# A change to a kernel

A Trainium2 kernel in raw Bass. Each change is traced through the code before it is run; then its result is given, and at the end why.

## The inputs

From the reference program:

~~~python
kernel_name = 'mk_gnn_preln_d4_gnn_r32_41b06c'
~~~

The reference program's inputs, by name, type and shape:

~~~text
x: float32 [3125, 96]
src: int32 [103125]
dst: int32 [103125]
edge_attr_64: float32 [103125, 64]
edge_weight: float32 [103125]
L1_gnn_W_e: float32 [256, 96]
L1_gnn_b_e: float32 [96]
L1_gnn_W_n: float32 [256, 96]
L1_gnn_b_n: float32 [96]
L2_gnn_W1: float32 [96, 96]
L2_gnn_b1: float32 [96]
L2_gnn_W2: float32 [96, 96]
L2_gnn_b2: float32 [96]
L2_gnn_gn1_w: float32 [96]
L2_gnn_gn1_b: float32 [96]
L2_gnn_gn1_a: float32 [96]
L2_gnn_gn2_w: float32 [96]
L2_gnn_gn2_b: float32 [96]
L2_gnn_gn2_a: float32 [96]
L3_gnn_W1: float32 [96, 96]
L3_gnn_b1: float32 [96]
L3_gnn_W2: float32 [96, 96]
L3_gnn_b2: float32 [96]
~~~

## The kernel

This version passes the check below. Parts that the changes do not touch are left out, as marked.

~~~python
from contextlib import ExitStack
import concourse.bass as bass
from concourse import mybir
F32, F16, BF16 = mybir.dt.float32, mybir.dt.float16, mybir.dt.bfloat16
I32, I16 = mybir.dt.int32, mybir.dt.int16
ALU = mybir.AluOpType
ACT = mybir.ActivationFunctionType
AX = mybir.AxisListType
P = 128
N, D, E, DE = 3125, 96, 103125, 64
NT = -(-N // P)
NP = NT * P
# ... lines 13 to 15 left out
WIN = 8
NW = NP // WIN
WPT = P // WIN
WC = WIN * NT
CH = 4
FEW = CH - 1
GW = 4
NG = NW // GW
GT = 2 * (GW - 1) + CH
FRONT = 2 * (GW - 1)
SE = 6
NS = 135
LONG = 4
NL = -(-NS // LONG)
TS = NS * SE
TAIL = -(-E // P) - (NS - 1) * SE
QW = 32
NO_NODE = 4000
H0 = 450
TCLAMP = -(-E // P)
ETC = TCLAMP + 16
ETB = TCLAMP + CH
ETK = FRONT + TCLAMP + GT + 2
# ... lines 39 to 42 left out
PARTS = 3
# ... lines 44 to 47 left out
RING = 5
EVAC0 = 7
TG = ((0, 7), (7, 13), (13, 19), (19, 25))
# ... lines 51 to 55 left out
SQ = 3
SPARE = range(13, 18)
class Scope:
    def __init__(self, nc, ctx, stage):
        self.nc, self.ctx, self.stage = nc, ctx, stage
    def sb(self, name, shape, dt):
        return self.ctx.enter_context(self.nc.sbuf_tensor(f"{self.stage}_{name}", shape, dt))
    def ps(self, name, shape, dt=F32):
        return self.ctx.enter_context(self.nc.psum_tensor(f"{self.stage}_{name}", shape, dt))
# ... lines 65 to 73 left out
def edge_ranges(nc, src_cols, dst_cols, dst_rows, w_cols, tab_d, tabs_d, base_d, row_d, pair_d, key, smod, weight, unscale, CT):
    with ExitStack() as ctx:
# ... lines 76 to 84 left out
        ident = m.sb("ident", [P, P], F32)
# ... lines 86 to 114 left out
        s_made = m.sem("constants_made")
# ... lines 116 to 131 left out
        def _(sp):
# ... lines 133 to 135 left out
            sp.wait_ge(s_made, 5)
# ... lines 137 to 147 left out
        def _(pool):
            small = dict(allow_small_or_imprecise_dtypes=True)
            nc.gpsimd.iota(colno[:, :], pattern=[[1, P]], base=0, channel_multiplier=0, **small).then_inc(s_made, 1)
            nc.gpsimd.iota(rowno[:, :], pattern=[[0, P]], base=0, channel_multiplier=1, **small).then_inc(s_made, 1)
            nc.gpsimd.memset(key[:, :], NOCOL).then_inc(s_made, 1)
            nc.gpsimd.memset(smod[:, :], 0.0).then_inc(s_made, 1)
            nc.gpsimd.memset(weight[:, :], 0.0).then_inc(s_made, 1)
            nc.gpsimd.iota(up[:, :], pattern=[[1, ET]], base=1, channel_multiplier=0, **small).then_inc(s_made, 1)
            nc.gpsimd.iota(down[:, :], pattern=[[-1, ET]], base=ET, channel_multiplier=0, **small).then_inc(s_made, 1)
            nc.gpsimd.iota(low[:, :], pattern=[[WIN, GW]], base=0, channel_multiplier=GW * WIN, **small).then_inc(s_made, 1)
            nc.gpsimd.iota(high[:, :], pattern=[[WIN, GW]], base=WIN, channel_multiplier=GW * WIN, **small).then_inc(s_made, 1)
            nc.gpsimd.iota(shift[:, :], pattern=[[2, GW]], base=0, channel_multiplier=0, **small).then_inc(s_made, 1)
            pool.wait_ge(s_part, 1)
            nc.gpsimd.tensor_tensor(rest, weight[:, :], pair[:, 1, :, 0], ALU.subtract).then_inc(s_rest, 1)
        @block.scalar
        def _(act):
            def twice(a, column):
                nc.scalar.activation(pair[:, a, :, :], column.unsqueeze(2).to_broadcast([P, ETK, 2]), ACT.Copy).then_inc(s_part, 1)
# ... lines 166 to 174 left out
        def _(pe):
# ... lines 176 to 182 left out
            pe.transpose(wide[0:1, 0:P], largest[:, :], ident[:, :]).then_inc(s_wide, 1)
# ... lines 184 to 186 left out
        def _(dve):
            do = Chain(dve, s_v)
            dve.wait_ge(s_made, 2)
            do(nc.vector.tensor_tensor(ident[:, :], rowno[:, :], colno[:, :], ALU.is_equal))
# ... lines 191 to 193 left out
            nc.vector.tensor_tensor(spread[:, 0, :, :], ident[:, :].unsqueeze(1).to_broadcast([P, EG, P]),
                                    least[:, :].unsqueeze(2).to_broadcast([P, EG, P]), ALU.mult).then_inc(s_diag, 1)
            do(nc.vector.tensor_reduce(most[:, :], rowsI[:, :, :], AX.X, ALU.max))
            do(nc.vector.tensor_scalar(most[:, :], most[:, :], float(N - 1), None, ALU.min))
            nc.vector.tensor_tensor(spread[:, 1, :, :], ident[:, :].unsqueeze(1).to_broadcast([P, EG, P]),
                                    most[:, :].unsqueeze(2).to_broadcast([P, EG, P]), ALU.mult).then_inc(s_diag, 1)
# ... lines 200 to 206 left out
            dve.wait_ge(s_made, 4)
            do(nc.vector.tensor_scalar(tileI, srcI[:, :], 7, None, ALU.logical_shift_right))
            do(nc.vector.tensor_scalar(srcI[:, :], srcI[:, :], P - 1, None, ALU.bitwise_and))
            do(nc.vector.scalar_tensor_tensor(key[:, edges], dstI[:, :], float(NT), tileI, ALU.mult, ALU.add))
            do(nc.vector.tensor_scalar(key[:, edges], key[:, edges], 0.5, None, ALU.mult))
# ... lines 212 to 224 left out
            dve.wait_ge(s_made, 10)
# ... lines 226 to 236 left out
            do(nc.vector.scalar_tensor_tensor(begin[:, :], r1[:, :], -1.0, shift[:, :], ALU.mult, ALU.subtract))
# ... lines 238 to 242 left out
            do(nc.vector.tensor_tensor(begin[:, :], group[:, 1:GW + 1], shift[:, :], ALU.subtract))
            do(nc.vector.tensor_reduce(group[:, GW + 1:], begin[:, :], AX.X, ALU.max))
            do(nc.vector.scalar_tensor_tensor(begin[:, 0:1], group[:, GW + 1:], float(-FEW), group[:, 0:1],
                                              ALU.add, ALU.is_gt))
            do(nc.vector.scalar_tensor_tensor(group[:, GW + 1:], group[:, GW + 1:], float(-CH), group[:, 0:1],
# ... lines 248 to 255 left out
            do(nc.vector.scalar_tensor_tensor(top[:, :], top[:, :], float(N - 1), base[:, :], ALU.min, ALU.subtract))
# ... lines 257 to 259 left out
            whole, odd = NS // LONG, NS % LONG
            for row, add, of in ((0, 0.0, base), (1, 1.0, spanI)):
                nc.vector.tensor_scalar(stepI[:, 0:whole, row, :], of[:, 0:whole * LONG].rearrange("p (e i) -> p e i", i=LONG),
                                        add, None, ALU.add).then_inc(s_tables, 1)
                nc.vector.tensor_scalar(stepI[:, whole, row, 0:odd], of[:, whole * LONG:],
                                        add, None, ALU.add).then_inc(s_tables, 1)
def build_matrices(nc, tab_d, pair_d, key, smod, weight, unscale, CT, indeg, spare, C_d, W_d):
    NCOL = 3
    HALF = WC // 2
    with ExitStack() as ctx:
        m = Scope(nc, ctx, "build")
        tab = m.sb("tab", [1, NG + 1, GW + 2], I16)
        colsM = m.sb("colsM", [P, HALF, 2], F16)
        colsS = m.sb("colsS", [P, P // 2, 2], F16)
# ... lines 274 to 293 stand in the diff
        s_ready = m.sem("identity_made")
        s_taken = m.sem("waits_taken")
        s_tab = m.sem("table_loaded")
        s_cols = m.sem("target_columns_made")
        s_sw = m.sem("source_columns_loaded")
        s_hot = m.sem("source_onehots")
        s_made = m.sem("target_onehots")
        s_built = m.sem("window_built")
        s_evac = m.sem("window_out")
        s_xstep = m.sem("more_columns_made")
# ... lines 304 to 307 left out
        s_cst = [m.sem(f"C_stored{b}") for b in range(2)]
        s_wst = [m.sem(f"W_stored{r}") for r in range(4)]
        block = ctx.enter_context(nc.Block())
        def group_range(eng, regs, g):
            eng.load(regs, tab[0:1, bass.ds(g, 1), :])
            why = "edge_ranges clamps the tables"
            first = nc.s_assert_within(eng.snap(regs[0]), 0, FRONT + TCLAMP, skip_runtime_bounds_check_because=why)
            ends = [nc.s_assert_within(eng.snap(regs[1 + i]), 1, FRONT + TCLAMP + 1,
                                       skip_runtime_bounds_check_because=why) for i in range(GW)]
            return first, ends
        def group_over(eng, reg, g):
            eng.load([reg], tab[0:1, bass.ds(g, 1), GW + 1:GW + 2])
            return nc.s_assert_within(eng.snap(reg), 0, 2, skip_runtime_bounds_check_because="two flags")
        @block.gpsimd
        def _(pool):
            small = dict(allow_small_or_imprecise_dtypes=True)
            nc.gpsimd.iota(colsM[:, :, :].rearrange("p a b -> p (a b)"), pattern=[[1, WC]], base=0,
                           channel_multiplier=0, **small).then_inc(s_const, 1)
            nc.gpsimd.iota(colsS[:, :, :].rearrange("p a b -> p (a b)"), pattern=[[1, P]], base=0,
                           channel_multiplier=0, **small).then_inc(s_const, 1)
            nc.gpsimd.iota(rowh, pattern=[[0, P]], base=0, channel_multiplier=1, **small).then_inc(s_const, 1)
            nc.gpsimd.iota(bases[:, 1, :], pattern=[[HALF, GW]], base=-GW * HALF, channel_multiplier=0,
                           **small).then_inc(s_const, 1)
            nc.gpsimd.memset(stride[:, :], float(GW * HALF)).then_inc(s_const, 1)
            pool.wait_ge(s_const, 5)
            pool.wait_ge(s_tab, 16)
            reg = pool.alloc_register("pool_bound")
            def columns(b, g):
                pool.load([reg], tab[0:1, bass.ds(g, 1), 0:1])
# ... lines 337 to 349 stand in the diff
                        key[:, bass.ds(t + 2 * odd, 2 * CH)].rearrange("p (i c) -> p i c", c=CH).unsqueeze(3).to_broadcast([P, 2, CH, 2]),
                        at.unsqueeze(2).unsqueeze(3).to_broadcast([P, 2, CH, 2]), ALU.subtract).then_inc(s_cols, 1)
                pool.wait_ge(s_cols, n + 3)
                pool.sem_inc(s_taken, 1)
            with pool.Fori(0, NG // 2) as pair:
                columns(0, pair * 2)
                columns(1, pair * 2 + 1)
            columns(0, NG)
        @block.sync
        def _(sp):
            sp.dma_start(tab[:, :, :], tab_d[0:NG + 1, :].rearrange("(o q) b -> o q b", o=1)).then_inc(s_tab, 16)
            reg = sp.alloc_register("sp_bound")
            def columns(b, g):
                sp.load([reg], tab[0:1, bass.ds(g, 1), 0:1])
                t = nc.s_assert_within(sp.snap(reg), 0, FRONT + TCLAMP,
                                       skip_runtime_bounds_check_because="edge_ranges clamps the tables")
                sp.dma_start(sw[:, b, :, :, :].rearrange("p a t z -> p a (t z)"),
                             pair_d[:, :, bass.ds(t * 2, 2 * GT)]).then_inc(s_sw, 16)
            def store(j, b):
                for u in range(WPT):
# ... lines 370 to 376 stand in the diff
                            columns(u // GW % 2, g + 2)
                    sp.wait_ge(s_evac, j * (2 * WPT) + 2 * u + 2 + EVAC0)
# ... lines 379 to 385 stand in the diff
            columns(1, 1)
            with sp.Fori(0, NT // 2) as pair:
                store(pair * 2, 0)
                store(pair * 2 + 1, 1)
            store(NT - 1, 0)
            for b in range(2):
                sp.wait_ge(s_cst[b], 16 * (NT // 2 + 1 - b) + 1)
            for r in range(4):
                sp.wait_ge(s_wst[r], 16 * (NW // 4) + 1)
        @block.vector
        def _(dve):
            dve.wait_ge(s_const, 5)
            nc.vector.tensor_tensor(ident[:, :], rowh, colsS[:, :, :].rearrange("p a b -> p (a b)"), ALU.is_equal).then_inc(s_ready, 1)
            nc.vector.tensor_scalar(colsM[:, :, :], colsM[:, :, :], 0.5, None, ALU.mult).then_inc(s_ready, 1)
            dve.wait_ge(s_ready, 2)
            dve.wait_ge(s_tab, 16)
            regs = [dve.alloc_register(f"dve_bound{r}") for r in range(GW + 2)]
            over = dve.alloc_register("dve_over")
            more = dve.alloc_register("dve_more")
            dve.reg_mov(more, 0)
# ... lines 406 to 439 stand in the diff
                dve.wait_ge(s_xstep, n + 3)
                nc.vector.tensor_tensor(Mx[:, :], colsM[:, :, :].rearrange("p a b -> p (a b)"),
                                        kx[:, :].to_broadcast([P, WC]), ALU.is_equal).then_inc(s_xstep, 1)
                nc.vector.tensor_tensor(restx[:, 0:1], weight[:, bass.ds(t, 1)], wx[:, 0:1], ALU.subtract).then_inc(s_xstep, 1)
                dve.wait_ge(s_xstep, n + 5)
                nc.vector.tensor_copy(wx[:, 1:2], restx[:, 0:1]).then_inc(s_xstep, 1)
                dve.wait_ge(s_xstep, n + 6)
# ... lines 447 to 477 stand in the diff
            for b in range(2):
                pe.sem_inc(s_cst[b], 1)
            for r in range(4):
                pe.sem_inc(s_wst[r], 1)
            pe.wait_ge(s_tab, 16)
            pe.wait_ge(s_ready, 2)
            regs = [pe.alloc_register(f"pe_bound{r}") for r in range(GW + 2)]
            over = pe.alloc_register("pe_over")
            more = pe.alloc_register("pe_more")
            pe.reg_mov(more, 0)
            def products(b, i, tiles):
                for u in tiles:
# ... lines 490 to 496 stand in the diff
            def more_products(i):
                for part in range(PARTS):
                    out = win[:, i, 0:WC] if part == 0 else win[:, i, WC:2 * WC]
                    mm = pe.matmul(out, Sx[:, part, :], Mx[:, :], start=False, stop=False, skip_group_check=True)
                return mm
            def turn(j, b):
                pe.wait_ge(s_ct, j * len(TG) + len(TG))
# ... lines 504 to 519 stand in the diff
                        with pe.If(past > 1):
                            first, ends = group_range(pe, regs, g)
                            with pe.If(ends[i] > first + (2 * i + CH)):
                                with pe.Fori(first + (2 * i + CH), ends[i], 1):
                                    pe.reg_add(more, more, 1)
                                    pe.wait_ge(s_xmade, pe.snap(more))
                                    more_products(i).then_inc(s_xused, 1)
                        products(q % 2, i, range(FEW - 1, FEW)).then_inc(s_built, 1)
                        if before and q == 0 and i == 1:
                            turn(j - 1, 1 - b)
            node_tile(0, 0, False)
            with pe.Fori(0, NT // 4) as four:
                for u in range(4):
                    node_tile(four * 4 + 1 + u, (1 + u) % 2, True)
            turn(NT - 1, 0)
        @block.scalar
        def _(act):
            act.preload_act_table(ACT.Copy)
            def turned(j, g):
                first, end = TG[g]
                act.wait_ge(s_tp, j * len(TG) + g + 1)
                nc.scalar.activation(CT[:, bass.ds(j, 1), first * P:end * P],
                                     tp[:, g, 0:end - first, :].rearrange("p k d -> p (k d)").unsqueeze(1), ACT.Copy,
                                     accum_out=indeg[:, bass.ds(j * len(TG) + g, 1)]).then_inc(s_ct, 1)
# ... lines 544 to 551 stand in the diff
                    nc.scalar.activation(Wwin[:, u % 4, :], win[:, u % 4, WC:2 * WC], ACT.Copy,
                                         scale=unscale[:, :]).then_inc(s_evac, 1)
                    if before and u in (3, 5, 7, 9):
                        turned(j - 1, (u - 3) // 2)
            act.wait_ge(s_ready, 2)
            node_tile(0, 0, False)
            with act.Fori(0, NT // 2) as pair:
                node_tile(pair * 2 + 1, 1, True)
                node_tile(pair * 2 + 2, 0, True)
            for g in range(len(TG)):
                turned(NT - 1, g)
def layernorm_relu(nc, do, act_do, x, out, stat, scratch, eps=LN_EPS):
# ... lines 564 to 566 left out
    do(nc.vector.tensor_tensor(out, x, mean.unsqueeze(2).to_broadcast([P, NT, D]), ALU.subtract))
# ... lines 568 to 572 left out
    do(nc.vector.scalar_tensor_tensor(out, out, 0.0, rstd.unsqueeze(2).to_broadcast([P, NT, D]), ALU.max, ALU.mult))
def propagate(nc, x_in, x, CT, indeg, src_cols, We, be, Wn, bn, ident, first, P_d, Q_d):
# ... lines 575 to 578 left out
    with ExitStack() as ctx:
# ... lines 580 to 582 left out
        U = m.sb("U", [P, 2, NT, 2, D], F16)
        one = m.sb("one", [P, 1], F16)
# ... lines 585 to 601 left out
        tp = m.ps("tp", [P, 512])
        deg = tp
# ... lines 604 to 630 left out
        def _(sp):
            sp.dma_start(x[:, :, :], x_in.rearrange("(k p) f -> p k f", p=P)).then_inc(s_x, 16)
            for i, (w, b) in enumerate(((We, be), (Wn, bn))):
                sp.dma_start(Wt[:, 0, i * D:(i + 1) * D], w[0:D, :]).then_inc(s_w, 16)
                sp.dma_start(Wt[:, 1, i * D:(i + 1) * D], w[D:2 * D, :]).then_inc(s_w, 16)
                sp.dma_start(bias[:, i * D:(i + 1) * D],
                             b.rearrange("(o f) -> o f", o=1).to_broadcast([P, D])).then_inc(s_w, 16)
            sp.dma_start(first[:, :], src_cols[:, 0:SE]).then_inc(s_w, 16)
# ... lines 639 to 649 left out
        def _(pool):
            small = dict(allow_small_or_imprecise_dtypes=True)
            nc.gpsimd.iota(ident[:, :], pattern=[[1, P]], base=0, channel_multiplier=0, **small).then_inc(s_c, 1)
            nc.gpsimd.iota(rowno[:, :], pattern=[[0, 1]], base=0, channel_multiplier=1, **small).then_inc(s_c, 1)
        @block.vector
        def _(dve):
# ... lines 656 to 663 left out
            do(nc.vector.tensor_scalar(ident[:, :], ident[:, :], rowno[:, :], None, ALU.is_equal))
# ... lines 665 to 676 left out
            do(nc.vector.tensor_tensor(g[:, :, :], h[:, :, :], gd[:, :].unsqueeze(2).to_broadcast([P, NT, D]), ALU.mult))
# ... lines 678 to 680 left out
            do(nc.vector.tensor_tensor(h[:, :, :], h[:, :, :], U[:, 0, :, 0, :], ALU.subtract))
# ... lines 682 to 687 left out
            def moments(q):
# ... lines 689 to 692 left out
                do(nc.vector.tensor_tensor(g[:, t, :], x[:, t, :], mean[:, t].unsqueeze(2).to_broadcast([P, 5, D]), ALU.subtract))
# ... lines 694 to 697 left out
            def normal(q):
# ... lines 699 to 701 left out
                do(nc.vector.scalar_tensor_tensor(g[:, t, :], g[:, t, :], 0.0, rstd[:, t].unsqueeze(2).to_broadcast([P, 5, D]),
# ... lines 703 to 731 left out
            def step(nxt, at, n):
                for k in range(NT):
# ... lines 734 to 737 left out
                    nc.vector.tensor_tensor(d[:, k % RING, :], v[:, k % RING, :], U[:, nxt, k, 0, :], ALU.subtract).then_inc(s_d, 1)
# ... lines 739 to 744 left out
        def _(act):
# ... lines 746 to 758 left out
            def last_step():
                for k in range(STEPS):
# ... lines 761 to 765 left out
                    if 0 <= t < NT:
                        act.wait_ge(s_tp, t + 1)
                        nc.scalar.activation(hT[:, t % 2, :], tp[0:D, 0:P], ACT.Copy).then_inc(s_hT, 1)
# ... lines 769 to 792 left out
        def _(pe):
# ... lines 794 to 796 left out
            for k in range(NT):
                for t in range(NT):
                    mm = pe.matmul(deg[:, k:k + 1], CT[:, t, k * P:(k + 1) * P], one[:, :],
                                   start=(t == 0), stop=(t == NT - 1))
            mm.then_inc(s_deg, 1)
            def node_tile(cur, k, n):
                pe.wait_ge(s_lo, n + k + 1)
                pe.wait_ge(s_s, n + k + 1)
                for t in range(NT):
                    if k == 0:
                        pe.wait_ge(s_u, n + t + 1)
                    mm = pe.matmul(acc[:, k % RING, 0:2 * D], CT[:, t, k * P:(k + 1) * P],
                                   U[:, cur, t, :, :].rearrange("p a f -> p (a f)"),
                                   start=(t == 0), stop=(t == NT - 1))
                mm.then_inc(s_acc, 1)
# ... lines 812 to 814 left out
            def last_step(cur):
                for k in range(NT + PROD):
# ... lines 817 to 819 left out
                    if 0 <= t < NT:
# ... lines 821 to 823 left out
                        pe.transpose(tp[0:D, 0:P], g[:, t, :], ident[:, :]).then_inc(s_tp, 1)
# ... lines 825 to 838 left out
def gated_edges(nc, src_cols, dst_cols, w_cols, attr, We, Wn, tabs_d, base_d, row_d, P_d, Q_d, ident, first_srcs, x, wdeg):
    D2 = 2 * D
    DK = DE + QW
    DG = D + 2
    with ExitStack() as ctx:
        m = Scope(nc, ctx, "layer1")
        aggT = m.sb("aggT", [DG, NP], F32)
# ... lines 846 to 854 left out
        strides = m.sb("strides", [P, NP // QW + 1], F32)
# ... lines 856 to 869 left out
        G = m.sb("G", [P, 2, SE, DG], F32)
# ... lines 871 to 883 left out
        s_taken = m.sem("waits_taken")
# ... lines 885 to 910 left out
        def step_ranges(eng, reg):
            return nc.s_assert_within(eng.snap(reg), 1, NP // QW, skip_runtime_bounds_check_because=why)
        def four_steps(eng, bases, counts, turn):
            eng.load(bases + counts, tab[0:1, bass.ds(turn, 1), :])
        def keep_three(eng, past, regs):
            for a, b in zip(past, regs[LONG - 3:]):
# ... lines 917 to 919 left out
        def past(b, v):
            return nc.s_assert_within(b + v * QW, 0, N - 1, skip_runtime_bounds_check_because=why)
        @block.sync
        def _(sp):
            bases = [sp.alloc_register(f"sp_base{r}") for r in range(LONG)]
# ... lines 925 to 938 left out
            def loads(j, s):
                two = slice(2 * j, 2 * j + 2)
                edges = bass.ds(s * (SE * P), 2 * SE * P)
                sp.wait_ge(s_z, s + 2)
                sp.sem_inc(s_taken, 1)
                sp.dma_start(rows[DE:DK, two, :].rearrange("p i e -> p (i e)"),
                             row_d[:, edges].to_broadcast([QW, 2 * SE * P])).then_inc(s_pair[j], 16)
                sp.dma_start(left[0:DE, two, :].rearrange("p i e -> p (i e)"), attr[:, edges]).then_inc(s_pair[j], 16)
                for i in range(2 * j, 2 * j + 2):
                    sp.dma_start(right[DE:DK, i, :], Q_d[bass.ds(step_base(sp, bases[i]), QW), :]).then_inc(s_pair[j], 16)
            def more_loads(base, count):
                b = step_base(sp, base)
                n = step_ranges(sp, count)
                with sp.If(n > 1):
                    with sp.Fori(1, n, 1) as v:
                        sp.wait_ge(s_xz, sp.snap(more) + 1)
                        sp.sem_inc(s_taken, 1)
                        sp.reg_add(more, more, 1)
                        sp.dma_start(rightx[DE:DK, :], Q_d[bass.ds(past(b, v), QW), :]).then_inc(s_xQ, 16)
            four_steps(sp, bases, counts, 0)
            loads(0, 0)
            with sp.Fori(0, NL - 1) as four:
                loads(1, four * LONG + 2)
                for i in range(2):
                    more_loads(bases[i], counts[i])
# ... lines 964 to 974 left out
        def _(pool):
# ... lines 976 to 978 left out
            nc.gpsimd.iota(strides[:, :], pattern=[[QW, NP // QW + 1]], base=0, channel_multiplier=0, **small).then_inc(s_c, 1)
            for s in range(NS):
# ... lines 981 to 985 left out
                for u in range(tiles(s)):
                    at_u = first_srcs[:, u:u + 1] if s == 0 else srcs[:, s * SE + u:s * SE + u + 1]
                    nc.gpsimd.indirect_dma_start(
                        R[:, i, u, :], None, P_d,
                        bass.IndirectOffsetOnAxis(ap=at_u, axis=0)).then_inc(s_R[i], 16)
        @block.vector
        def _(dve):
            do = Chain(dve, s_v)
            bases = [dve.alloc_register(f"dve_base{r}") for r in range(LONG)]
# ... lines 995 to 1001 left out
            def turned(i, s, turn):
                if i % 2 == 0:
                    dve.wait_ge(s_pair[i // 2], turn * 64 + 64)
                nc.vector.tensor_scalar(left[DE:DK, i, :], rows[DE:DK, i, :], offs[DE:DK, bass.ds(s, 1)], None,
                                        ALU.is_equal).then_inc(s_hT, 1)
            def more_turned(i, s, count):
                n = step_ranges(dve, count)
                with dve.If(n > 1):
                    with dve.Fori(1, n, 1) as v:
# ... lines 1011 to 1015 left out
                        nc.vector.tensor_scalar(leftx[DE:DK, :], rows[DE:DK, i, :], offx[DE:DK, :], None,
                                                ALU.is_equal).then_inc(s_xT, 1)
                    dve.wait_ge(s_xz, dve.snap(more_t) + 1)
                    dve.sem_inc(s_taken, 1)
            def onehots(h, s):
                nc.vector.tensor_copy(G[:, h, :, D:D + 1], ew[:, bass.ds(s * SE, SE)].unsqueeze(2))
                nc.vector.tensor_tensor(hot[:, h, :, :], slots[:, :].unsqueeze(1).to_broadcast([P, SE, QW]),
                                        near[:, bass.ds(s * SE, SE)].unsqueeze(2).to_broadcast([P, SE, QW]),
                                        ALU.is_equal)
# ... lines 1025 to 1029 left out
            def logs(h, i, s):
# ... lines 1031 to 1034 left out
                nc.vector.scalar_tensor_tensor(z[:, h, 0:n, 0:D], R[:, i, 0:n, 0:D], 0.0, y[:, h, 0:n, 0:D],
                                               ALU.min, ALU.subtract).then_inc(s_ms, 1)
# ... lines 1037 to 1044 left out
            def accumulate(h, s, base, count):
# ... lines 1046 to 1051 left out
                first = (s + 2) * SE
                if not isinstance(s, int):
                    first = nc.s_assert_within(first, 0, TS + SE,
                                               skip_runtime_bounds_check_because="one range before the first step")
                with dve.If(n > 1):
                    with dve.Fori(1, n, 1) as v:
                        dve.reg_add(more_a, more_a, 1)
                        nc.vector.tensor_tensor(nearx[:, :], near[:, bass.ds(first, SE)],
                                                strides[:, bass.ds(v, 1)].to_broadcast([P, SE]), ALU.subtract).then_inc(s_xnear, 1)
                        dve.wait_ge(s_xnear, dve.snap(more_a))
                        nc.vector.tensor_tensor(hotx[:, :, :], slots[:, :].unsqueeze(1).to_broadcast([P, SE, QW]),
                                                nearx[:, :].unsqueeze(2).to_broadcast([P, SE, QW]),
                                                ALU.is_equal).then_inc(s_xhot, 1)
# ... lines 1065 to 1068 left out
                        dve.sem_inc(s_taken, 1)
# ... lines 1070 to 1168 left out
        def _(pe):
# ... lines 1170 to 1176 left out
            bases = [pe.alloc_register(f"pe_base{r}") for r in range(LONG)]
# ... lines 1178 to 1188 left out
            def sums(i, s, turn, count):
# ... lines 1190 to 1200 left out
                with pe.If(n > 1):
                    with pe.Fori(1, n, 1):
# ... lines 1203 to 1205 left out
                        for u in range(last + 1):
                            mm = pe.matmul(out[u], leftx[:, u * P:(u + 1) * P], rightx[:, :], start=False, stop=False,
                                           skip_group_check=True)
                        mm.then_inc(s_xz, 1)
# ... lines 1210 to 1212 left out
            def aggregate(h, s, count):
# ... lines 1214 to 1217 left out
                for u in range(last + 1):
                    mm = pe.matmul(acc[h][0:DG, 0:QW], G[:, h, u, :], hot[:, h, u, :], start=(u == 0), stop=(u == last))
                mm.then_inc(s_seg, 1)
                with pe.If(n > 1):
                    with pe.Fori(1, n, 1):
                        pe.reg_add(more_s, more_s, 1)
                        pe.wait_ge(s_xhot, pe.snap(more_s))
                        for u in range(last + 1):
                            mm = pe.matmul(acc[h][0:DG, 0:QW], G[:, h, u, :], hotx[:, u, :], start=(u == 0),
                                           stop=(u == last))
                        mm.then_inc(s_xseg, 1)
# ... lines 1229 to 1244 left out
            for k in range(NT):
                q = k // 5
                mm = pe.transpose(turn[q // 3][:, q % 3, k % 5 * DG:(k % 5 + 1) * DG], aggT[:, k * P:(k + 1) * P],
                                  ident[0:DG, 0:DG])
                if k % 5 == 4:
                    mm.then_inc(s_turn, 1)
# ... lines 1251 to 1270 left out
def residual_gcn(nc, x, ident, C_d, layers):
    slots, last = turn_plan()
    halves = (range(0, NT // 2), range(NT // 2, NT))
    with ExitStack() as ctx:
# ... lines 1275 to 1296 left out
        tp = m.ps("tp", [P, 512])
# ... lines 1298 to 1330 left out
        def _(sp):
            for i, (w, b, gw, gb, ga) in enumerate(layers):
                sp.dma_start(W[:, i, :], w).then_inc(s_par, 16)
                for q, vct in enumerate((b, gw, gb, ga)):
                    sp.dma_start(vec[:, i, q, :], vct.rearrange("(o f) -> o f", o=1).to_broadcast([P, D])).then_inc(s_par, 16)
# ... lines 1336 to 1355 left out
        def _(dve):
# ... lines 1357 to 1362 left out
            def centre(q):
# ... lines 1364 to 1366 left out
                nc.vector.tensor_tensor(h[:, t, :], x[:, t, :], mean_x[:, t].unsqueeze(2).to_broadcast([P, 5, D]),
                                        ALU.subtract).then_inc(s_xc, 1)
# ... lines 1369 to 1380 left out
            def low(i, q):
                t = piece(q)
                dve.wait_ge(s_hi, 5 * i + q + 1)
                nc.vector.tensor_tensor(U[:, t, 1, :], h[:, t, :], U[:, t, 0, :], ALU.subtract).then_inc(s_U, 1)
# ... lines 1385 to 1417 left out
            def shifted(i):
# ... lines 1419 to 1421 left out
                nc.vector.tensor_tensor(cv[:, 0, :], cv[:, 0, :], mid, ALU.subtract).then_inc(s_cv0, 1)
# ... lines 1423 to 1492 left out
        def _(act):
# ... lines 1494 to 1508 left out
            def turned(i, n):
# ... lines 1510 to 1512 left out
                nc.scalar.activation(hT[:, n % 2, :], tp[0:D, 0:P], ACT.Copy).then_inc(s_hT, 1)
# ... lines 1514 to 1552 left out
        def _(pe):
# ... lines 1554 to 1556 left out
            def turn(i, n):
# ... lines 1558 to 1560 left out
                pe.transpose(tp[0:D, 0:P], agg[:, n % AB, :], ident[:, :]).then_inc(s_tp, 1)
# ... lines 1562 to 1569 left out
            for i in range(NL):
# ... lines 1571 to 1576 left out
                for j in range(FIRST):
                    for k in range(20, NT):
                        mm = product(j, k)
                    mm.then_inc(s_acc, 1)
                if i == 0:
                    pe.wait_ge(s_W, 2)
                for n in range(FIRST, NT):
                    for half in range(2):
# ... lines 1585 to 1593 left out
                        if half == 0:
                            if i == 0:
                                for q, (first, end) in enumerate(CG):
                                    if n == first:
                                        pe.wait_ge(s_C[q], 16 * (end - first))
                            pe.wait_ge(s_agg, i * NT + n - FIRST + 1)
                        for k in halves[half]:
                            mm = product(n, k)
                    mm.then_inc(s_acc, 1)
# ... lines 1603 to 1609 left out
                for n, rows in ((NT - 2, P), (NT - 1, LAST)):
# ... lines 1611 to 1614 left out
                    mm = pe.matmul(tot[:, D:2 * D], ones[0:rows, :], sq[0:rows, n % SQ, :], start=False, stop=(n == NT - 1),
                                   skip_group_check=True)
                mm.then_inc(s_tot, 1)
# ... lines 1618 to 1629 left out
def weighted_gcn(nc, x, W_d, wdeg, layers, out):
    RW = 9
    RT = 3
# ... lines 1633 to 1637 left out
    with ExitStack() as ctx:
# ... lines 1639 to 1642 left out
        V = m.sb("V", [P, NL, NT, D], F32)
        ident = m.sb("ident", [P, P], F32)
# ... lines 1645 to 1651 left out
        part = m.sb("part", [P, 2, D], F32)
        ex = m.sb("ex", [P, 5, D], F32)
        tp = m.ps("tp", [P, 4, 512])
# ... lines 1655 to 1683 left out
        def _(sp):
            for i, (w, b) in enumerate(layers):
                sp.dma_start(W[:, i, :], w).then_inc(s_par, 16)
                sp.dma_start(bias[:, i, :], b.rearrange("(o f) -> o f", o=1).to_broadcast([P, D])).then_inc(s_par, 16)
# ... lines 1688 to 1704 left out
        def _(dve):
# ... lines 1706 to 1711 left out
            def log_softmax(g):
# ... lines 1713 to 1722 left out
                nc.vector.tensor_tensor(x[:, t, :], x[:, t, :], stat[:, 2, t].unsqueeze(2).to_broadcast([P, 5, D]),
                                        ALU.subtract).then_inc(s_fin, 1)
# ... lines 1725 to 1780 left out
        def _(act):
# ... lines 1782 to 1800 left out
            def turned(i, k):
                act.wait_ge(s_tp, i * NT + k + 1)
                nc.scalar.activation(hT[:, k % 2, :], tp[0:D, k % 4, 0:P], ACT.Copy if i == 0 else ACT.Relu).then_inc(s_hT, 1)
# ... lines 1804 to 1825 left out
        def _(pe):
            pe.wait_ge(s_par, 16 * 2 * NL)
            def turned(i, k):
# ... lines 1829 to 1832 left out
                pe.transpose(tp[0:D, k % 4, 0:P], h[:, k, :], ident[:, :]).then_inc(s_tp, 1)
            def product(i, k):
                pe.wait_ge(s_hT, i * NT + k + 1)
                pe.matmul(tp[:, k % 4, P:P + D], hT[:, k % 2, :], W[:, i, :], start=True, stop=True).then_inc(s_pr, 1)
# ... lines 1837 to 1842 left out
            for i in range(NL):
                base = i * NT
                for n in range(NT):
# ... lines 1846 to 1849 left out
                    for k in range(NT):
                        if n == 0:
                            pe.wait_ge(s_V, base + k + 1)
                        mm = pe.matmul(acc[:, n % 4, 0:D], turn[:, (base + n) % RT, k, :], V[:, i, k, :],
                                       start=(k == 0), stop=(k == NT - 1))
                    mm.then_inc(s_acc, 1)
# ... lines 1856 to 1864 left out
def gnn(nc, x, src_cols, dst_cols, dst_rows, attr, w_cols, We, be, Wn, bn, W1, b1, W2, b2,
# ... lines 1866 to 1875 left out
    with ExitStack() as outer:
        o = Scope(nc, outer, "nodes")
        xs = o.sb("x", [P, NT, D], F32)
        ident = o.sb("ident", [P, P], F32)
        first = o.sb("first_sources", [P, SE], I32)
        with ExitStack() as inner:
            g = Scope(nc, inner, "graph")
            indeg = g.sb("indeg", [P, NT * len(TG)], F32)
            CT = g.sb("CT", [P, NT, NP], F16)
            with ExitStack() as ctx:
                m = Scope(nc, ctx, "edges")
                key = m.sb("key", [P, ETK], F32)
# ... lines 1888 to 1933 left out
~~~

## The check

Each version is built for the chip and then run in the instruction-level simulator with its race detector on. The run must end, and the outputs must be finite and agree with the reference within bounds. A version can fail by a data race, a semaphore race, a deadlock, NaN or inf, wrong values, a read of memory that it has not written, or a refusal by the build. The simulator fills memory that was never written with NaN and refuses most reads of bytes that still belong to an earlier tile.

## Change 1, to the kernel above

~~~diff
--- before.py
+++ after.py
@@ -274,20 +274,20 @@
         ident = m.sb("ident", [P, P], F16)
         bases = m.sb("bases", [P, 2, GW], F32)
         stride = m.sb("stride", [P, GW], F32)
-        kw = m.sb("kw", [P, 2, GW, CH, 2], F16)
+        kw = m.sb("kw", [P, 2, CH, GW, 2], F16)
         sw = m.sb("sw", [P, 2, PARTS, GT, 2], F16)
         words = spare[:, :, :].rearrange("p k f -> p (k f)")
-        MW = GW * CH * HALF
-        M = words[:, 0:MW].bitcast(F16).rearrange("p (i c a z) -> p i c a z", i=GW, c=CH, z=2)
-        Wwin = words[:, MW:MW + 4 * WC].rearrange("p (r c) -> p r c", r=4)
+        CW = NP // 2
+        Wwin = words[:, CW:CW + 4 * WC].rearrange("p (r c) -> p r c", r=4)
+        M = m.sb("M", [P, 2, CH, GW, HALF, 2], F16)
         S = m.sb("S", [P, 2, PARTS, GT, P // 2, 2], F16)
-        Cblk = m.sb("Cblk", [P, 2, NT, P], F16)
+        Cblk = [words[:, 0:CW].bitcast(F16).rearrange("p (k d) -> p k d", d=P), m.sb("Cblk", [P, NT, P], F16)]
         kx = m.sb("kx", [P, 1], F16)
         wx = m.sb("wx", [P, PARTS - 1], F16)
         restx = m.sb("restx", [P, 1], F32)
         Mx = m.sb("Mx", [P, WC], F16)
         Sx = m.sb("Sx", [P, PARTS, P], F16)
-        rowh = Cblk[:, 0, 0, :]
+        rowh = Cblk[0][:, 0, :]
         win = m.ps("win", [P, 4, 512])
         tp = m.ps("tp", [P, 4, 8, P], F16)
         s_const = m.sem("constants_made")
@@ -337,13 +337,13 @@
                 t = nc.s_assert_within(pool.snap(reg), 0, FRONT + TCLAMP,
                                        skip_runtime_bounds_check_because="edge_ranges clamps the tables")
                 n = g * NCOL
-                pool.wait_ge(s_made, g * GW + GW + 1)
+                pool.wait_ge(s_hot, g + 1)
                 pool.sem_inc(s_taken, 1)
                 nc.gpsimd.tensor_tensor(bases[:, b, :], bases[:, 1 - b, :], stride[:, :], ALU.add).then_inc(s_cols, 1)
                 pool.wait_ge(s_cols, n + 1)
                 pool.sem_inc(s_taken, 1)
                 for odd in range(2):
-                    pairs = kw[:, b, :, :, :].rearrange("p (i o) c z -> p i o c z", o=2)[:, :, odd, :, :]
+                    pairs = kw[:, b, :, :, :].rearrange("p c (i o) z -> p i o c z", o=2)[:, :, odd, :, :]
                     at = bases[:, b, :].rearrange("p (i o) -> p i o", o=2)[:, :, odd]
                     nc.gpsimd.tensor_tensor(
                         pairs,
@@ -370,7 +370,7 @@
                     if u % GW == 0:
                         g = j * (WPT // GW) + u // GW
                         if u < WPT - GW or not isinstance(j, int):
-                            sp.wait_ge(s_made, g * GW + 1 + 2 * GW)
+                            sp.wait_ge(s_made, g + 2)
                             sp.sem_inc(s_taken, 1)
                             sp.wait_ge(s_sw, (g + 2) * 16)
                             sp.sem_inc(s_taken, 1)
@@ -379,7 +379,7 @@
                     sp.dma_start(W_d[bass.ds(j, 1), :, u * WC:(u + 1) * WC].rearrange("o p c -> p (o c)"),
                                  Wwin[:, u % 4, :]).then_inc(s_wst[u % 4], 16)
                 sp.dma_start(C_d[bass.ds(j, 1), :, :].rearrange("o p c -> p (o c)"),
-                             Cblk[:, b, :, :].rearrange("p k d -> p (k d)")).then_inc(s_cst[b], 16)
+                             Cblk[b].rearrange("p k d -> p (k d)")).then_inc(s_cst[b], 16)
             sp.wait_ge(s_tab, 16)
             columns(0, 0)
             sp.wait_ge(s_sw, 16)
@@ -406,34 +406,22 @@
             TILE = [P, GT, P // 2, 2]
             def sources(b, g):
                 dve.wait_ge(s_sw, g * 16 + 16)
-                nc.vector.tensor_tensor(S[:, bass.ds(b, 1), 0, :, :, :].rearrange("p o t a z -> p (o t) a z"),
-                                        colsS[:, :, :].unsqueeze(1).to_broadcast(TILE),
-                                        sw[:, bass.ds(b, 1), 0, :, :].rearrange("p o t z -> p (o t) z").unsqueeze(2).to_broadcast(TILE),
-                                        ALU.is_equal).then_inc(s_hot, 1)
-            def weighted(b, part, g):
-                if part == 0:
-                    dve.wait_ge(s_hot, g + 1)
-                nc.vector.tensor_tensor(S[:, bass.ds(b, 1), 1 + part, :, :, :].rearrange("p o t a z -> p (o t) a z"),
-                                        S[:, bass.ds(b, 1), 0, :, :, :].rearrange("p o t a z -> p (o t) a z"),
-                                        sw[:, bass.ds(b, 1), 1 + part, :, :].rearrange("p o t z -> p (o t) z").unsqueeze(2).to_broadcast(TILE),
-                                        ALU.mult)
-            def targets(b, i, w, past):
-                def onehots(first, end):
-                    shape = [P, end - first, HALF, 2]
-                    return nc.vector.tensor_tensor(
-                        M[:, i, first:end, :, :], colsM[:, :, :].unsqueeze(1).to_broadcast(shape),
-                        kw[:, bass.ds(b, 1), i, first:end, :].rearrange("p o c z -> p (o c) z").unsqueeze(2).to_broadcast(shape),
-                        ALU.is_equal)
-                dve.wait_ge(s_built, w + 1)
-                dve.sem_inc(s_taken, 1)
-                with dve.If(past > 0):
-                    onehots(FEW, CH)
-                onehots(0, FEW).then_inc(s_made, 1)
+                nc.vector.tensor_tensor(S[:, b, 0, :, :, :], colsS[:, :, :].unsqueeze(1).to_broadcast(TILE),
+                                        sw[:, b, 0, :, :].unsqueeze(2).to_broadcast(TILE), ALU.is_equal).then_inc(s_hot, 1)
+            def targets(b, first, end):
+                shape = [P, (end - first) * GW, HALF, 2]
+                nc.vector.tensor_tensor(M[:, b, first:end, :, :, :].rearrange("p c i a z -> p (c i) a z"),
+                                        colsM[:, :, :].unsqueeze(1).to_broadcast(shape),
+                                        kw[:, b, first:end, :, :].rearrange("p c i z -> p (c i) z").unsqueeze(2).to_broadcast(shape),
+                                        ALU.is_equal)
+            def weighted(b, part):
+                return nc.vector.tensor_tensor(S[:, b, 1 + part, :, :, :], S[:, b, 0, :, :, :],
+                                               sw[:, b, 1 + part, :, :].unsqueeze(2).to_broadcast(TILE), ALU.mult)
             def one_more(b, i, t):
                 dve.wait_ge(s_xused, dve.snap(more) + 1)
                 n = dve.snap(more) * 6
                 dve.reg_add(more, more, 1)
-                nc.vector.tensor_tensor(kx[:, :], key[:, bass.ds(t, 1)], bases[:, bass.ds(b, 1), i], ALU.subtract).then_inc(s_xstep, 1)
+                nc.vector.tensor_tensor(kx[:, :], key[:, bass.ds(t, 1)], bases[:, b, i:i + 1], ALU.subtract).then_inc(s_xstep, 1)
                 nc.vector.tensor_copy(wx[:, 0:1], weight[:, bass.ds(t, 1)]).then_inc(s_xstep, 1)
                 nc.vector.tensor_tensor(Sx[:, 0, :], colsS[:, :, :].rearrange("p a b -> p (a b)"),
                                         smod[:, bass.ds(t, 1)].to_broadcast([P, P]), ALU.is_equal).then_inc(s_xstep, 1)
@@ -447,31 +435,31 @@
                 nc.vector.tensor_tensor(Sx[:, 1:PARTS, :], Sx[:, 0, :].unsqueeze(1).to_broadcast([P, PARTS - 1, P]),
                                         wx[:, :].unsqueeze(2).to_broadcast([P, PARTS - 1, P]), ALU.mult).then_inc(s_xmade, 1)
             def group(b, g):
+                dve.wait_ge(s_built, g * GW + GW)
+                dve.sem_inc(s_taken, 1)
+                sources(b, g)
                 past = group_over(dve, over, g)
-                for i in range(GW):
-                    if i == 0:
-                        dve.wait_ge(s_cols, g * NCOL + NCOL)
-                    targets(b, i, g * GW + i, past)
-                    with dve.If(past > 1):
-                        first, ends = group_range(dve, regs, g)
+                dve.wait_ge(s_cols, g * NCOL + NCOL)
+                with dve.If(past > 0):
+                    targets(b, FEW, CH)
+                targets(b, 0, FEW)
+                dve.wait_ge(s_hot, g + 2)
+                weighted(b, 0)
+                weighted(b, 1).then_inc(s_made, 1)
+                with dve.If(past > 1):
+                    first, ends = group_range(dve, regs, g)
+                    for i in range(GW):
                         with dve.If(ends[i] > first + (2 * i + CH)):
                             with dve.Fori(first + (2 * i + CH), ends[i], 1) as t:
                                 one_more(b, i, t)
-                    if i == 0:
-                        dve.wait_ge(s_built, g * GW + GW)
-                        sources(b * -1 + 1, g + 1)
-                    elif i < PARTS:
-                        weighted(b * -1 + 1, i - 1, g + 1)
-            sources(0, 0)
-            for part in range(PARTS - 1):
-                weighted(0, part, 0)
             with dve.Fori(0, NG // 2) as pair:
-                with dve.Fori(0, 2) as b:
+                for b in range(2):
                     group(b, pair * 2 + b)
         @block.tensor
         def _(pe):
-            pe.sem_inc(s_built, GW)
-            pe.sem_inc(s_made, 2 * GW)
+            pe.sem_inc(s_built, 2 * GW)
+            pe.sem_inc(s_made, 1)
+            pe.sem_inc(s_hot, 1)
             pe.sem_inc(s_xused, 1)
             pe.sem_inc(s_evac, EVAC0)
             pe.sem_inc(s_ct, 4)
@@ -490,7 +478,7 @@
                     for part in range(PARTS):
                         out = win[:, i, 0:WC] if part == 0 else win[:, i, WC:2 * WC]
                         mm = pe.matmul(out, S[:, b, part, 2 * i + u, :, :].rearrange("p a z -> p (a z)"),
-                                       M[:, i, u, :, :].rearrange("p a z -> p (a z)"),
+                                       M[:, b, u, i, :, :].rearrange("p a z -> p (a z)"),
                                        start=(u == 0 and part == 0), stop=(u == FEW - 1 and part in (0, PARTS - 1)),
                                        skip_group_check=True)
                 return mm
@@ -504,16 +492,16 @@
                 pe.wait_ge(s_evac, j * (2 * WPT) + 2 * WPT + EVAC0 - 1)
                 for g, (first, end) in enumerate(TG):
                     for k in range(first, end):
-                        mm = pe.transpose(tp[:, g, k - first, :], Cblk[:, b, k, :], ident[:, :])
+                        mm = pe.transpose(tp[:, g, k - first, :], Cblk[b][:, k, :], ident[:, :])
                     mm.then_inc(s_tp, 1)
             def node_tile(j, b, before):
                 for q in range(WPT // GW):
                     g = j * (WPT // GW) + q
                     past = group_over(pe, over, g)
+                    pe.wait_ge(s_made, g + 2)
                     for i in range(GW):
                         w = g * GW + i
                         pe.wait_ge(s_evac, 2 * w + 1)
-                        pe.wait_ge(s_made, w + 1 + 2 * GW)
                         products(q % 2, i, range(FEW - 1))
                         with pe.If(past > 0):
                             products(q % 2, i, range(FEW, CH))
@@ -544,8 +532,8 @@
             def node_tile(j, b, before):
                 act.wait_ge(s_cst[b], (j - b) * 8 + 1)
                 for u in range(WPT):
-                    act.wait_ge(s_built, j * WPT + u + 1 + GW)
-                    nc.scalar.activation(Cblk[:, b, :, u * WIN:(u + 1) * WIN],
+                    act.wait_ge(s_built, j * WPT + u + 1 + 2 * GW)
+                    nc.scalar.activation(Cblk[b][:, :, u * WIN:(u + 1) * WIN],
                                          win[:, u % 4, 0:WC].rearrange("p (d k) -> p k d", d=WIN),
                                          ACT.Copy, scale=0.5).then_inc(s_evac, 1)
                     act.wait_ge(s_wst[u % 4], j * 64 + u // 4 * 16 + 1)
~~~

### Trace

1. The diff, in order.
- Allocations: `kw` becomes [P, 2, CH, GW, 2]. `M` leaves `words` for its own two-slot tensor. `Cblk[0]` moves into `words`, and `Cblk[1]` keeps its own tensor. `rowh` becomes `Cblk[0][:, 0, :]`.
- Pool: `columns` waits `s_hot` ≥ g+1 instead of `s_made`, and the `kw` view is reordered.
- Sync: the wait becomes `s_made` ≥ g+2, and the store source becomes `Cblk[b]`.
- Vector: targets are built per group. `sources`, `targets` and `weighted` all run inside `group(b, g)`, and the inner runtime loop becomes Python.
- Tensor: initial increments are `s_built` 8, `s_made` 1 and a new `s_hot` 1. The matmul reads `M[:, b, u, i]`, and there is one `s_made` wait per group.
- Scalar: `s_built` is offset by 8, and the copy writes `Cblk[b]`.

2. Shapes. NT = 25, NP = 3200, WC = 200, HALF = 100, NG = 100, GT = 10. `Cblk[0]` is 1600 words, which is 3200 F16 = 25 × 128. `Wwin` takes words 1600 to 2399. The old `MW` was 4·4·100 = 1600, so the use of `words` stays at 2400 and that view is no longer than before.

3. New views. In `kw[:, b]` viewed as "p c (i o) z -> p i o c z", selecting `odd` leaves [P, 2, CH, 2], which matches the other operand. Merging (c i) in `M[:, b, first:end]` is contiguous, since i has 4 entries of 200. For FEW:CH the shape is [P, 4, 100, 2], and for 0:FEW it is [P, 12, 100, 2]. The matmul's `M[:, b, u, i]` is 200 contiguous F16, and `q % 2` equals g % 2 because WPT/GW = 4. The indexing holds.

4. Does `rowh` conflict with the C block? Pool writes it, and Vector reads it after `s_const` ≥ 5 to form `ident`. Scalar writes `Cblk[0]` only after `act.wait_ge(s_ready, 2)`, and one of those increments is the `ident` instruction's. The wait closes it.

5. Reuse of `S[b]` and `M[b]`. Vector at group g waits `s_built` ≥ 4g+4, with an initial 8.
- Groups 0 and 1 pass at 4 and 8.
- Group 2 needs 12, the four windows of group 0.
- Group 99 needs 400, meaning 392 products, through group 97.

Each window's `s_built` follows its last product, so slot b has been consumed before it is rewritten.

6. Consumers of the group. `weighted(b, 1)` increments `s_made`, so after group g it is g+2. PE waits g+2. `weighted` itself follows `s_hot` ≥ g+2, the full sum of the initial 1 and g+1 sources, so its read of `S[:, b, 0]` is ordered. The targets are earlier on Vector's strict FIFO, and the last `weighted` carries the increment. The Trainium skill warns that the pipeline drain does not protect an immediate same-engine read, but the read here is PE's, and further Vector instructions lie between the targets and that increment.

7. Pool and Sync progress. Pool `columns(0, 0)` needs `s_hot` ≥ 1. `columns(b, g)` for g = 1 needs 2, from `sources(0)`, and the last, g = 100, needs 101 = 1 + 100. Vector waits `s_cols` only after issuing `sources(b, g)`, so no cycle forms. Overwriting `kw[b]` at g needs the targets of g−2 finished. `sources(g-1)` comes after them in FIFO order, which supports the reuse. Sync loads g+2 after `s_made` ≥ g+2, when group g's weights are made. The last reader of `sw[b]` is `weighted(b, 1)` of g, so that closes too.

8. Scalar's offset. Window w finishes at `s_built` = 8 + w + 1, and the wait `j * WPT + u + 1 + 2 * GW` is that value. `Cblk[b]` is reused after `s_cst[b]` as before.

9. Is the new shared increment on `s_hot` ordered? PE executes `sem_inc(s_built, 2 * GW)`, then `sem_inc(s_made, 1)`, then `sem_inc(s_hot, 1)`. Vector's `sources(0)` waits `s_built` ≥ 4 and `s_sw` ≥ 16, neither of which follows PE's `s_hot` increment. Pool's first wait, `s_hot` ≥ 1, can therefore be met by PE's increment or by Vector's. `s_made` differs: its first Vector increment follows `s_hot` ≥ 2, which includes PE's later increment. The old Pool wait on `s_made` was safe likewise, since Vector's first increment of it followed Pool's `s_cols`. So `s_hot` has an unordered pair, and this suspicion stays open.

10. Space, in bytes per partition. `M` is 2·4·4·200·2 = 12800 new bytes, and `Cblk` falls from 12800 to 6400, so the growth is 6400. Build scope after the change:
- `tab` 101·6·2 = 1212
- `colsM` 400, `colsS` 256, `ident` 256
- `bases` 32, `stride` 16, `kw` 128, `sw` 240
- `M` 12800
- `S` 2·3·10·128·2 = 15360
- `Cblk[1]` 6400
- `kx`, `wx`, `restx` 2 + 4 + 4 = 10
- `Mx` 400, `Sx` 768

The sum is 38278.

11. Live outside it: `CT` 25·3200·2 = 160000, `x` 25·96·4 = 9600, `ident` 512, `first` 24, `indeg` 400. `key` has ETK = 6 + 806 + 10 + 2 = 824, so 3296. These come to 173832, and with the build 212110. `smod` and `weight` are also live. Their allocations are left out, but `weight` is subtracted against an ETK-wide `pair` column. If they are tensors of their own, at F32 they add 6592, and at two bytes each 3296. The total is then 218702 or 215406, plus the small `unscale`.

12. The limit. The Trainium skill gives 224 KiB active and about 208 KiB usable after the 16 KiB descriptor scratch, or 212992. The kernel issues indirect DMAs from Pool, whose descriptors use that scratch. Before the change the F32 total is 212302, which just fits. Afterwards it is about 5.7 KB over, and even the two-byte reading is 2.4 KB over. Could `spare` be a separate tensor that frees space? Its 2400 words equal `x`, already counted once, and a separate one would only add. The sum does not close.

13. Ranking. Space is met first, when the build allocates `M`, `S` or `Cblk`, and it does not depend on schedule. The `s_hot` pair would come next, in the simulator. What remains uncertain is the builder's exact reserve and the unseen allocations. The forecast is a refusal for lack of SBUF.

Verdict before the run: the build refuses it (chance of passing: 24 in 100).

### Result

The version failed with a semaphore race.

~~~text
SemaphoreRace: DVE (I-958) increments semaphore 124:build_source_onehots from 1 to 2 and is not ordered after Pool (I-295)'s wait for it >= 1, which can be met by PE (I-1511) (incremented it to 1) and also by this update: on hardware the wait may pass after either.
~~~

## Trying a fix

Step 9's pair: PE (I-1511) and DVE (I-958), from `sources`, can each meet Pool (I-295)'s `s_hot` wait. PE must increment `s_made` and `s_hot` before `s_built`, which gates DVE. Separately, dropping `sources` for group 100 leaves Sync's last `sw` load unawaited, so the patch drops it too.

~~~diff
--- before.py
+++ after.py
@@ -370,5 +370,5 @@
                     if u % GW == 0:
                         g = j * (WPT // GW) + u // GW
-                        if u < WPT - GW or not isinstance(j, int):
+                        if u < WPT - 2 * GW or not isinstance(j, int):
                             sp.wait_ge(s_made, g + 2)
                             sp.sem_inc(s_taken, 1)
@@ -458,7 +458,7 @@
         @block.tensor
         def _(pe):
-            pe.sem_inc(s_built, 2 * GW)
             pe.sem_inc(s_made, 1)
             pe.sem_inc(s_hot, 1)
+            pe.sem_inc(s_built, 2 * GW)
             pe.sem_inc(s_xused, 1)
             pe.sem_inc(s_evac, EVAC0)
~~~

DVE's first `s_built` wait now follows both PE increments, so every DVE increment of `s_hot` or `s_made` follows PE's. Moving `s_hot` alone would have left `s_made` unordered. The load bound stops at group 99, whose 1600 counts DVE awaits; group 100's `sw` has no reader. No space is added. The risk left is a data race in the reuse of `kw` or `M`, which the first error may have hidden; the counts speak against it. Chance of passing: 80 in 100.

The patched version passed the check.

The pass confirms that the prologue order closes the fault; the patched version was not run on a chip. It takes back none of the change. That PE "must increment" both first is too strong: a Vector wait for `s_hot` ≥ 1 before the loop would also do. Dropping the load was not tested alone; a closing Sync wait for 1616 would instead await it. Pool's readerless `columns(0, NG)` remains.

## Why change 1 failed

For a wait for at least a count, an increment that it did not count is safe when ordered after the wait, or after the increments that it counted; the change gave neither. In the earlier kernel the first held, through `s_cols`; the patch supplies the second.

By the code this pair does no harm on the chip: Pool's first `columns` overwrites nothing still needed, and `dve.wait_ge(s_hot, g + 2)` needs both increments at group 0. For this pair the patch removes the missing order that the check refuses, not wrong values.

The trace in hindsight. Step 9 found the pair and described it correctly: "Pool's first wait, `s_hot` ≥ 1, can therefore be met by PE's increment or by Vector's." Step 13 then ranked it below a space refusal.

Step 12 is false where it says "The sum does not close", and step 13's forecast of a refusal rests on it. Its arithmetic recounts correctly (38278, 173832, 218702 or 215406), but 212992 was taken as this builder's exact limit from the Trainium skill's approximate 208 KiB, and the `smod` and `weight` sizes were estimated without their allocations. The run reached the simulator, so the build placed everything, and the patched version changes no allocation. Which term was wrong, the limit or the live set, is not shown.

The trace itself gave a warning: its F32 sum put the passing kernel only 690 bytes below the assumed limit, with some allocations unseen. A certain ordering fault read from printed lines should have outranked that estimate.

Step 7 also passes over the last `sw` load, for group 100, which lost its only waiter with the old `sources` call. No run showed a failure from it.

To carry over. When a change gives a semaphore increments from two engines, check each wait on it for at least a count: an increment that the wait does not count is safe when ordered after that wait or after the increments that it counts. Do not let a space total built on an approximate limit and unseen allocations outrank an ordering fault read from printed lines.
